# A change to a kernel

A Trainium2 kernel in Tile. Each change is traced through the code before it is run; then its result is given, and at the end why.

## The inputs

The reference program's inputs, by name, type and shape:

~~~text
x: float32 [16, 512, 512]
ctx_768: float32 [16, 120, 384]
g_xattn: float32 [1]
g_ffn: float32 [1]
L0_xattn_Wq: float32 [512, 512]
L0_xattn_bq: float32 [512]
L0_xattn_Wk: float32 [384, 512]
L0_xattn_bk: float32 [512]
L0_xattn_Wv: float32 [384, 512]
L0_xattn_bv: float32 [512]
L0_xattn_Wo: float32 [512, 512]
L0_xattn_bo: float32 [512]
L0_ffn_weight_q: int8 [512, 512]
L0_ffn_weight_scale: float32 [512]
L0_ffn_bias: float32 [512]
~~~

## The kernel

This version passes the check below.

~~~python
from contextlib import ExitStack
import concourse.bass as bass
import concourse.tile as tile
from concourse import mybir, bass_isa
from concourse.masks import make_identity
from concourse._compat import with_exitstack
FP = mybir.dt.float32
HP = mybir.dt.float16
I8 = mybir.dt.int8
I32 = mybir.dt.int32
AF = mybir.ActivationFunctionType
ALU = mybir.AluOpType
AX = mybir.AxisListType
PSUM = bass.MemoryType.PSUM
B, S, D, DC, KV = 16, 512, 512, 384, 120
NS = S // 128
NJ = 4
NG = 4
CQ = D // 128
CK = DC // 128
MAGIC = 12582912.0
PERIOD = 43.0
PBUFS = 4
XBUFS = 4
QSBUFS = 4
MSH = 2.0 ** -15
EXPMASK = 0x7F800000
@with_exitstack
def flamingo(ctx, tc, x, y, g_x, g_f, Wq, bq, Wk, bk, Wv, bv, Wo, bo, w8, wsc, fb, out):
    nc = tc.nc
    act, dve, pool, pe, sp = nc.scalar, nc.vector, nc.gpsimd, nc.tensor, nc.sync
    cp = ctx.enter_context(tc.tile_pool(name="const", bufs=1))
    xp = ctx.enter_context(tc.tile_pool(name="xp", bufs=XBUFS))
    fp = ctx.enter_context(tc.tile_pool(name="fp", bufs=2))
    ffp = ctx.enter_context(tc.tile_pool(name="ffp", bufs=4))
    hp = ctx.enter_context(tc.tile_pool(name="hp", bufs=1))
    qsp = ctx.enter_context(tc.tile_pool(name="qsp", bufs=QSBUFS))
    pp = ctx.enter_context(tc.tile_pool(name="pp", bufs=PBUFS))
    op = ctx.enter_context(tc.tile_pool(name="op", bufs=4))
    sm = ctx.enter_context(tc.tile_pool(name="sm", bufs=3))
    ps_s = ctx.enter_context(tc.tile_pool(name="ps_s", bufs=2, space=PSUM))
    ps_o = ctx.enter_context(tc.tile_pool(name="ps_o", bufs=1, space=PSUM))
    ps_g = ctx.enter_context(tc.tile_pool(name="ps_g", bufs=2, space=PSUM))
    x_v = x.rearrange("b (p s) d -> b p s d", s=NS)
    o_v = out.rearrange("b (p s) d -> b p s d", s=NS)
    xt = {}
    plan = []
    base = [0.0]
    def at(t, f, *args):
        plan.append((base[0] + t, len(plan), f, args))
    bias3 = cp.tile([128, 3, NJ], FP)
    gates = cp.tile([128, 2], FP)
    tg = cp.tile([128, 2], FP)
    mhalf = cp.tile([128, NS], FP)
    magic = cp.tile([128, 1], FP)
    ident = cp.tile([128, 128], HP)
    sel = cp.tile([KV, NG, 32], FP)
    ks = [cp.tile([97, NG, NJ, KV], HP, name=f"ks{i}") for i in range(2)]
    kd = cp.tile([128, NJ, NG, KV], HP)
    yhl = cp.tile([128, 2, DC], HP)
    part = cp.tile([128, 16], FP)
    stat = cp.tile([128, 8], FP)
    sall = cp.tile([128, 8], FP)
    p_q = cp.tile([128, 1], FP)
    s_q = cp.tile([128, 1], FP)
    bq4 = cp.tile([128, NJ], FP)
    pv = cp.tile([128, 6], FP)
    iv = cp.tile([128, 6], FP)
    s8 = cp.tile([128, 4], FP)
    ay = cp.tile([128, 1], FP)
    py64 = cp.tile([128, 1], FP)
    s_k = cp.tile([128, 1], FP)
    c_k = cp.tile([128, 1], FP)
    c_v = cp.tile([128, 1], FP)
    bks = cp.tile([128, NJ], FP)
    s_o = cp.tile([128, 1], FP)
    c_o = cp.tile([128, 1], FP)
    e_s = cp.tile([128, 1], FP)
    w_q = cp.tile([128, 2, CQ, D], HP)
    w_k = cp.tile([128, 2, CK, D], HP)
    w_v = cp.tile([128, 2, CK, D], HP)
    w_o = cp.tile([128, 2, CQ, D], HP)
    w_f = cp.tile([128, CQ * CQ, 128], HP)
    w_fv = w_f.rearrange("p (o i) n -> p i o n", i=CQ)
    bvb = cp.tile([KV, D], FP)
    bob = cp.tile([128, D], FP)
    wsb = cp.tile([128, D], FP)
    fbb = cp.tile([128, D], FP)
    s_y = s8[:, 3:4]
    def load_x(b):
        xt[b] = xp.tile([128, NS, D], FP, tag="x", name=f"x{b}")
        sp.dma_start(out=xt[b], in_=x_v[b])
    def amax(dst, src, ax):
        dve.tensor_reduce(dst, src, ax, ALU.max, apply_absolute_value=True)
    def pow2(dst, src):
        dve.tensor_scalar(dst, src, 1e-12, None, ALU.max)
        dve.tensor_single_scalar(dst.bitcast(I32), dst.bitcast(I32), EXPMASK, ALU.bitwise_and)
    def plan_S():
        wf = {}
        y_f = y.rearrange("b k d -> (b k d)").rearrange("(p f) -> p f", p=128)
        NYF = B * KV * DC // 128 // 6
        src = {"q": Wq, "k": Wk, "v": Wv}
        dst = {"q": w_q, "k": w_k, "v": w_v, "o": w_o}
        nch = {"q": CQ, "k": CK, "v": CK, "o": CQ}
        scl = {"q": s_q, "k": s8[:, 0:1], "v": s8[:, 1:2], "o": s8[:, 2:3]}
        rows = {"bv": (bvb, bv), "bo": (bob, bo), "ws": (wsb, wsc), "fb": (fbb, fb)}
        col = {"q": 0, "k": 2, "v": 4, "o": 6}
        def consts():
            pool.memset(mhalf, -0.5)
            pool.memset(magic, MAGIC)
            make_identity(nc, ident)
            pool.memset(sel, 0.0)
            for g in range(NG):
                pool.memset(sel[:, g].rearrange("p (a b) -> p a b", b=NG)[:, :, g : g + 1], 1.0)
            pool.memset(yhl, 0.0)
            pool.memset(kd, 0.0)
        def krow(i):
            pool.memset(ks[i][96:97], -(2.0 ** 15))
        def ld(w, i):
            n = min(2, nch[w] - 2 * i)
            if w == "o":
                wf[w, i] = hp.tile([128, 2, D], FP, tag=("oh", "ol")[i], name=f"wf{w}{i}")
                for j in range(NJ):
                    act.dma_start(
                        out=wf[w, i][32 * j : 32 * j + 32],
                        in_=Wo[128 * j + 64 * i : 128 * j + 64 * i + 64, :].rearrange("(g d) n -> d g n", d=32),
                    )
            else:
                wf[w, i] = pp.tile([128, 2, D], FP, tag="P", name=f"wf{w}{i}")
                act.dma_start(
                    out=wf[w, i][:, 0:n, :],
                    in_=src[w][256 * i : 256 * i + 128 * n, :].rearrange("(c p) n -> p c n", p=128),
                )
        def mx(w, i):
            n = min(2, nch[w] - 2 * i)
            amax(part[:, col[w] + i : col[w] + i + 1], wf[w, i][:, 0:n, :], AX.XY)
        def hi(w, i):
            n = min(2, nch[w] - 2 * i)
            act.activation(dst[w][:, 0, 2 * i : 2 * i + n, :], wf[w, i][:, 0:n, :], AF.Copy, scale=scl[w])
        def lo(w, i):
            n = min(2, nch[w] - 2 * i)
            dve.scalar_tensor_tensor(
                dst[w][:, 1, 2 * i : 2 * i + n, :], wf[w, i][:, 0:n, :], scl[w],
                dst[w][:, 0, 2 * i : 2 * i + n, :], ALU.mult, ALU.subtract,
            )
        def ldb():
            for i, v in enumerate((bq, bk, bv)):
                act.dma_start(out=bias3[:, i, :], in_=v.rearrange("(j p) -> p j", p=128))
        def ldg():
            act.dma_start(out=gates[:, 0:1], in_=g_x.partition_broadcast(128))
            act.dma_start(out=gates[:, 1:2], in_=g_f.partition_broadcast(128))
        def ldrow(w):
            d, v = rows[w]
            act.dma_start(out=d, in_=v.partition_broadcast(d.shape[0]))
        def gate():
            act.activation(tg, gates, AF.Tanh)
        def statq():
            amax(stat[:, 1:2], bias3[:, 0, :], AX.X)
            dve.tensor_tensor(stat[:, 0:1], part[:, 0:1], part[:, 1:2], ALU.max)
        def allq():
            pool.partition_all_reduce(sall[:, 0:2], stat[:, 0:2], 128, bass_isa.ReduceOp.max)
        def scaleq():
            dve.scalar_tensor_tensor(p_q, sall[:, 1:2], 1.0 / 512, sall[:, 0:1], ALU.mult, ALU.add)
            pow2(p_q, p_q)
            dve.reciprocal(s_q, p_q)
            dve.tensor_scalar(s_q, s_q, 8.0, None, ALU.mult)
            dve.tensor_scalar(bq4, bias3[:, 0, :], s_q, 4.0, ALU.mult, ALU.mult)
        def ldy(i):
            wf["y", i] = qsp.tile([128, NYF], FP, tag="qs", name=f"ys{i}")
            sp.dma_start(out=wf["y", i], in_=y_f[:, i * NYF : (i + 1) * NYF])
        def mxy(i):
            amax(part[:, 10 + i : 11 + i], wf["y", i], AX.X)
        def stats():
            amax(stat[:, 3:4], bias3[:, 1, :], AX.X)
            amax(stat[:, 5:6], bias3[:, 2, :], AX.X)
            for w in "kvo":
                c = col[w]
                dve.tensor_tensor(stat[:, c : c + 1], part[:, c : c + 1], part[:, c + 1 : c + 2], ALU.max)
            amax(stat[:, 7:8], part[:, 10:16], AX.X)
        def alls():
            pool.partition_all_reduce(sall[:, 2:8], stat[:, 2:8], 128, bass_isa.ReduceOp.max)
        def scales():
            dve.tensor_scalar(ay, sall[:, 7:8], float(DC), None, ALU.mult)
            dve.tensor_copy(pv[:, 0:1], sall[:, 2:3])
            dve.tensor_copy(pv[:, 1:2], sall[:, 4:5])
            dve.tensor_copy(pv[:, 2:4], sall[:, 6:8])
            dve.scalar_tensor_tensor(pv[:, 4:5], sall[:, 2:3], ay, sall[:, 3:4], ALU.mult, ALU.add)
            dve.scalar_tensor_tensor(pv[:, 5:6], sall[:, 4:5], ay, sall[:, 5:6], ALU.mult, ALU.add)
            pow2(pv, pv)
            dve.reciprocal(iv, pv)
            dve.tensor_scalar(s8, iv[:, 0:4], 8.0, None, ALU.mult)
            dve.tensor_scalar(py64, pv[:, 3:4], 1.0 / 64, None, ALU.mult)
            dve.tensor_scalar(s_k, iv[:, 4:5], 2.0 ** 9, None, ALU.mult)
            dve.scalar_tensor_tensor(c_k, pv[:, 0:1], py64, s_k, ALU.mult, ALU.mult)
            dve.tensor_scalar(bks, bias3[:, 1, :], s_k, None, ALU.mult)
        def scales2():
            dve.tensor_tensor(c_v, pv[:, 1:2], py64, ALU.mult)
            dve.tensor_scalar(s_o, iv[:, 5:6], 2.0 ** 13, None, ALU.mult)
            dve.scalar_tensor_tensor(
                e_s, pv[:, 4:5], (32.0 ** -0.5) / (32.0 * 512.0), p_q, ALU.mult, ALU.mult
            )
            dve.scalar_tensor_tensor(c_o, pv[:, 5:6], 2.0 ** -16, pv[:, 2:3], ALU.mult, ALU.mult)
            dve.tensor_tensor(c_o, c_o, tg[:, 0:1], ALU.mult)
        def gated(w, i):
            act.activation(rows[w][0], rows[w][0], AF.Copy, scale=tg[:, i : i + 1])
        def ldf():
            wf["f"] = pp.tile([128, CQ * D // 4], I32, tag="P", name="w8t")
            act.dma_start(
                out=wf["f"].rearrange("p (c n) -> p c n", c=CQ), in_=w8.rearrange("(c p) n -> p c n", p=128)
            )
        def castf():
            wf["h"] = pp.tile([128, CQ * D], HP, tag="P", name="w8h")
            act.activation(wf["h"], wf["f"].bitcast(I8), AF.Copy)
        def trf():
            sp.dma_start_transpose(w_f, wf["h"])
        t = -86
        at(t, load_x, 0)
        at(t, ld, "q", 0)
        at(t + 0.7, ld, "q", 1)
        at(t + 0.7, consts)
        at(t + 1.3, ldb)
        at(t + 3, ldg)
        at(t + 4, gate)
        for i in range(6):
            at(t + 1 + 1.7 * i, ldy, i)
            at(t + 11 + 1.7 * i, mxy, i)
        for i in range(2):
            at(t + 4.5 + i, ld, "k", i)
            at(t + 7.5 + i, mx, "q", i)
            at(t + 14.1 + i, hi, "q", i)
            at(t + 15.2 + i, lo, "q", i)
            at(t + 17.5 + 1.2 * i, mx, "k", i)
            at(t + 16.5 + i, ld, "v", i)
            at(t + 21.4 + 1.2 * i, mx, "v", i)
            at(t + 17.7 + i, ld, "o", i)
            at(t + 23.5 + 1.2 * i, mx, "o", i)
            at(t + 30 + i, hi, "k", i)
            at(t + 30.8 + i, lo, "k", i)
            at(t + 34 + i, hi, "v", i)
            at(t + 34.8 + i, lo, "v", i)
            at(t + 40 + i, hi, "o", i)
            at(t + 40.8 + i, lo, "o", i)
            at(t + 6 + 2 * i, krow, i)
        at(t + 10, statq)
        at(t + 10.5, allq)
        at(t + 12, scaleq)
        at(t + 25.5, stats)
        at(t + 26.5, alls)
        at(t + 27.5, scales)
        at(t + 31.5, scales2)
        at(t + 20, ldrow, "bv")
        at(t + 20.7, ldrow, "bo")
        at(t + 21.4, ldrow, "ws")
        at(t + 22, ldrow, "fb")
        at(t + 36, gated, "bo", 0)
        at(t + 37, gated, "ws", 1)
        at(t + 38, gated, "fb", 1)
        at(t + 35, ldf)
        at(t + 42, castf)
        at(t + 50, trf)
    def rstd_of(mv, tagp, n):
        ve = sm.tile([128, n], FP, tag=tagp + "ve", name="ve")
        pool.tensor_scalar(ve, mv[:, :, 1], 1e-5, None, ALU.add)
        r0 = sm.tile([128, n], FP, tag=tagp + "r0", name="r0")
        pool.tensor_tensor(r0, ve, mhalf[:, 0:n], ALU.pow)
        t = sm.tile([128, n], FP, tag=tagp + "t", name="t")
        pool.tensor_tensor(t, r0, r0, ALU.mult)
        pool.tensor_tensor(t, t, ve, ALU.mult)
        pool.tensor_scalar(t, t, -0.5, 1.5, ALU.mult, ALU.add)
        return r0, t
    xT, V, QS, qhl, OT = {}, {}, {}, {}, {}
    def plan_A(b):
        box = {}
        def stats(s):
            if box.get("st") is None:
                box["st"] = sm.tile([128, NS, 6], FP, tag="st1", name="st1")
                box["mv"] = sm.tile([128, NS, 2], FP, tag="mv1", name="mv1")
            dve.bn_stats(box["st"][:, s, :], xt[b][:, s, :])
            dve.bn_aggr(box["mv"][:, s, :], box["st"][:, s, :])
        def scal1():
            box["rt"] = rstd_of(box["mv"], "a", NS)
        def scal2():
            box["r4"] = sm.tile([128, NS], FP, tag="r4", name="r4")
            dve.scalar_tensor_tensor(box["r4"], box["rt"][0], 4.0, box["rt"][1], ALU.mult, ALU.mult)
            box["m4"] = sm.tile([128, NS], FP, tag="m4", name="m4")
            dve.scalar_tensor_tensor(box["m4"], box["mv"][:, :, 0], -1.0, box["r4"], ALU.mult, ALU.mult)
        def norm(s):
            box["xf", s] = ffp.tile([128, D], FP, tag="f", name="xf")
            act.activation(
                box["xf", s], xt[b][:, s, :], AF.Identity,
                bias=box["m4"][:, s : s + 1], scale=box["r4"][:, s : s + 1],
            )
        def high(s):
            if box.get("xh") is None:
                box["xh"] = hp.tile([128, NS, D], HP, tag="xh", name="xh")
            act.activation(box["xh"][:, s, :], box["xf", s], AF.Copy)
        def low(s):
            if box.get("xl") is None:
                box["xl"] = hp.tile([128, NS, D], HP, tag="xl", name="xl")
            pool.tensor_tensor(box["xl"][:, s, :], box["xf", s], box["xh"][:, s, :], ALU.subtract)
        def addb():
            pool.dma_start(out=xt[b], in_=bob.unsqueeze(1).to_broadcast([128, NS, D]), accum_op=ALU.add)
        def tr(i):
            t = hp.tile([128, NS * CQ, 128], HP, tag=f"xT{i}", name=f"xT{i}")
            sp.dma_start_transpose(t, box[("xh", "xl")[i]].rearrange("p s d -> p (s d)"))
            xT[b, i] = t.rearrange("d (s c) p -> d c s p", c=CQ)
        if b:
            at(-60, load_x, b)
        for s in range(NS):
            at(-40 + 0.7 * s, stats, s)
        at(-37, scal1)
        at(-35.6, scal2)
        for s in range(NS):
            at(-35.4 + 1.6 * s, norm, s)
            at(-34.9 + 1.6 * s, high, s)
            at(-34.3 + 1.6 * s, low, s)
        at(-9, addb)
        at(-28.9, tr, 0)
        at(-27.2, tr, 1)
    def plan_K(b):
        i = b % 2
        box = {}
        def ld():
            box["y"] = hp.tile([KV, DC], FP, tag="y", name="yt")
            sp.dma_start(out=box["y"], in_=y[b])
        def yhigh():
            act.activation(yhl[0:KV, 0, :], box["y"], AF.Copy, scale=s_y[0:KV])
        def ylow():
            dve.scalar_tensor_tensor(
                yhl[0:KV, 1, :], box["y"], s_y[0:KV], yhl[0:KV, 0, :], ALU.mult, ALU.subtract
            )
        def tr():
            box["yT"] = hp.tile([128, 2, CK, 128], HP, tag="yT", name="yT")
            sp.dma_start_transpose(
                box["yT"].rearrange("d h c p -> d (h c) p"), yhl.rearrange("p h d -> p (h d)")
            )
        def kproj():
            yT = box["yT"]
            pk = ps_g.tile([128, NJ, KV], FP, tag="g", name="pk")
            for j in range(NJ):
                n = 0
                for c in range(CK):
                    for (wi, yi) in ((0, 0), (0, 1), (1, 0)):
                        pe.matmul(
                            pk[:, j, :], w_k[:, wi, c, 128 * j : 128 * j + 128], yT[:, yi, c, 0:KV],
                            start=n == 0, stop=n == 3 * CK - 1,
                        )
                        n += 1
            box["pk"] = pk
        def kfull():
            box["kf"] = hp.tile([128, NJ, KV], FP, tag="kf", name="kf")
            dve.scalar_tensor_tensor(
                box["kf"], box["pk"], c_k, bks.unsqueeze(2).to_broadcast([128, NJ, KV]),
                ALU.mult, ALU.add,
            )
        def khigh():
            box["kh"] = hp.tile([128, NJ, KV], HP, tag="kh", name="kh")
            act.activation(box["kh"], box["kf"], AF.Copy)
        def klow():
            box["kl"] = hp.tile([128, NJ, KV], HP, tag="kl", name="kl")
            pool.tensor_tensor(box["kl"], box["kf"], box["kh"], ALU.subtract)
        def dkd(g):
            r = slice(32 * g, 32 * g + 32)
            act.activation(kd[r, :, g, :], box["kf"][r], AF.Copy)
        def dks(g):
            r = slice(32 * g, 32 * g + 32)
            sp.dma_start(out=ks[i][0:32, g], in_=box["kh"][r])
            sp.dma_start(out=ks[i][32:64, g], in_=box["kh"][r])
            sp.dma_start(out=ks[i][64:96, g], in_=box["kl"][r])
        def vproj():
            yT = box["yT"]
            box["pv"] = pvv = ps_g.tile([KV, D], FP, tag="g", name="pvv")
            n = 0
            for c in range(CK):
                for (yi, wi) in ((0, 0), (0, 1), (1, 0)):
                    pe.matmul(
                        pvv, yT[:, yi, c, 0:KV], w_v[:, wi, c, :], start=n == 0, stop=n == 3 * CK - 1
                    )
                    n += 1
        def vfull():
            V[b] = fp.tile([KV, D], FP, tag="V", name="V")
            dve.scalar_tensor_tensor(V[b], box["pv"], c_v[0:KV], bvb, ALU.mult, ALU.add)
        at(-66, ld)
        at(-50, yhigh)
        at(-49.3, ylow)
        at(-48.5, tr)
        at(-40.5, kproj)
        at(-38.3, kfull)
        at(-37.6, khigh)
        at(-37, klow)
        for g in range(NG):
            at(-36.9 + 0.7 * g, dkd, g)
            at(-26 + 2 * g, dks, g)
        at(-7.0, vproj)
        at(-5.0, vfull)
    def plan_Q(b):
        box = {}
        def proj(j):
            box["p", j] = pq = ps_g.tile([128, S], FP, tag="g", name="pq")
            n = 0
            for c in range(CQ):
                for (wi, xi) in ((0, 0), (0, 1), (1, 0)):
                    pe.matmul(
                        pq.rearrange("p (s t) -> p s t", t=128),
                        w_q[:, wi, c, 128 * j : 128 * j + 128], xT[b, xi][:, c],
                        start=n == 0, stop=n == 3 * CQ - 1,
                    )
                    n += 1
        def high(j):
            if qhl.get(b) is None:
                qhl[b] = fp.tile([128, NJ, S], HP, tag="qh", name="qh")
            act.activation(qhl[b][:, j, :], box["p", j], AF.Identity, bias=bq4[:, j : j + 1])
        def low(j):
            if box.get("ql") is None:
                box["ql"] = hp.tile([128, NJ, S], HP, tag="xl", name="ql")
            dve.scalar_tensor_tensor(
                box["ql"][:, j, :], box["p", j], bq4[:, j : j + 1], qhl[b][:, j, :],
                ALU.add, ALU.subtract,
            )
        def qs_of(g):
            if QS.get((b, g)) is None:
                QS[b, g] = qsp.tile([97, NJ, S], HP, tag="qs", name=f"qs{b}_{g}")
            return QS[b, g]
        def stack(g):
            t = qs_of(g)
            r = slice(32 * g, 32 * g + 32)
            sp.dma_start(out=t[0:32], in_=qhl[b][r])
            sp.dma_start(out=t[32:64], in_=box["ql"][r])
            sp.dma_start(out=t[64:96], in_=qhl[b][r])
        def mx(j, s, n):
            if n == 2:
                pm = ps_s.tile([128, 2, 512], FP, tag="s", name="pm")
            else:
                pm = ps_g.tile([128, 1, 512], FP, tag="g", name="pm")
            box["m", j, s] = pm
            for k in range(n):
                pe.matmul(pm[:, k, 0 : NG * KV], qhl[b][:, j, 128 * (s + k) : 128 * (s + k) + 128],
                          kd[:, j], start=True, stop=True)
        def red(j, s, n):
            if box.get("M") is None:
                box["M"] = sm.tile([128, NS, NG, NJ], FP, tag="M", name="M")
            pm = box["m", j, s][:, :, 0 : NG * KV].rearrange("p s (g k) -> p s g k", k=KV)
            dve.tensor_reduce(box["M"][:, s : s + n, :, j], pm, AX.X, ALU.max)
        def mh():
            box["Mh"] = sm.tile([128, NS, NG * NJ], HP, tag="Mh", name="Mh")
            dve.tensor_scalar(box["Mh"], box["M"].rearrange("p s g j -> p s (g j)"), MSH, None, ALU.mult)
        def mt():
            box["pmt"] = pmt = ps_g.tile([16, S], FP, tag="g", name="pmt")
            for s in range(NS):
                pe.matmul(pmt[:, 128 * s : 128 * s + 128], box["Mh"][:, s, :], ident, start=True, stop=True)
        def me():
            box["mT"] = hp.tile([16, S], HP, tag="mT", name="mT")
            act.activation(box["mT"], box["pmt"], AF.Copy)
        def row(g):
            sp.dma_start(out=qs_of(g)[96:97], in_=box["mT"][4 * g : 4 * g + 4, :])
        for j in range(NJ):
            t = -24.6 + 2.7 * j
            at(t, proj, j)
            at(t + 2.7, high, j)
            at(t + 3.3, low, j)
            n = 2 if j < 2 else 1
            for s in range(0, NS, n):
                at(-21 + 1.05 * (NS * j + s), mx, j, s, n)
                at(-20.65 + 1.05 * (NS * j + s), red, j, s, n)
        for g in range(NG):
            at(-13 + 2 * g, stack, g)
            at(-3.2 + 0.66 * g, row, g)
        at(-4.4, mh)
        at(-4.2, mt)
        at(-3.8, me)
    def plan_D(b):
        i = b % 2
        last = b == B - 1
        cols = [slice(0, S // 2), slice(S // 2, S)] if last else [slice(0, S)]
        box = {}
        P = {}
        def sc(g, h):
            box["s", g, h] = pss = ps_s.tile([KV, 2, S], FP, tag="s", name="pss")
            for k in range(2):
                j = 2 * h + k
                pe.matmul(pss[:, k, :], ks[i][:, g, j, :], QS[b, g][:, j, :], start=True, stop=True)
        def ex(g, h):
            P[g, h] = pp.tile([KV, 2, S], FP, tag="P", name="P")
            act.activation(P[g, h], box["s", g, h], AF.Exp, scale=e_s[0:KV])
        def av(g):
            if box.get("den") is None:
                box["den"] = ps_o.tile([128, S], FP, tag="den", name="den")
            box["o"] = po = ps_o.tile([128, S], FP, tag="o", name="po")
            for j in range(NJ):
                r = slice(32 * j, 32 * j + 32)
                pe.matmul(po[r], V[b][:, 128 * j + 32 * g : 128 * j + 32 * g + 32],
                          P[g, j // 2][:, j % 2, :], start=True, stop=True, tile_position=(0, 32 * j))
            for j in range(NJ):
                r = slice(32 * j, 32 * j + 32)
                pe.matmul(box["den"][r], sel[:, g, :], P[g, j // 2][:, j % 2, :],
                          start=g == 0, stop=g == NG - 1, tile_position=(0, 32 * j))
        def ev(g):
            box["u", g] = op.tile([128, S], FP, tag="ou", name="ou")
            act.activation(box["u", g], box["o"], AF.Copy, scale=s_o)
        def rec(c):
            if box.get("rc") is None:
                box["rc"] = hp.tile([128, S], FP, tag="rc", name="rc")
            dve.reciprocal(box["rc"][:, cols[c]], box["den"][:, cols[c]])
        def shuf(g, c):
            box["R", g, c] = ffp.tile([128, D], FP, tag="f", name="R")[:, 0 : S // len(cols)]
            dve.stream_shuffle(box["R", g, c], box["rc"][:, cols[c]], [g] * 32)
        def mul(g, c):
            u = box["u", g][:, cols[c]]
            eng = dve if last else pool
            eng.tensor_tensor(u, u, box["R", g, c], ALU.mult)
        def high(g, c):
            if OT.get((b, 0)) is None:
                OT[b, 0] = hp.tile([128, NG, S], HP, tag="oh", name="oh")
            act.activation(OT[b, 0][:, g, cols[c]], box["u", g][:, cols[c]], AF.Copy)
        def low(g, c):
            if OT.get((b, 1)) is None:
                OT[b, 1] = hp.tile([128, NG, S], HP, tag="ol", name="ol")
            pool.tensor_tensor(
                OT[b, 1][:, g, cols[c]], box["u", g][:, cols[c]], OT[b, 0][:, g, cols[c]], ALU.subtract
            )
        for g in range(NG):
            for h in range(2):
                t = 1.5 + 2.05 * (2 * g + h)
                at(t, sc, g, h)
                at(t + 0.6, ex, g, h)
            at(t + 1.5, av, g)
            at(t + 3.5, ev, g)
        for c in range(len(cols)):
            at(19 + 6 * c, rec, c)
            for g in range(NG):
                at(22.4 + 0.65 * g + 6 * c, shuf, g, c)
                at((23.0, 24.1, 26.4, 28.7)[g] + 6 * c, mul, g, c)
                at((24.3, 25.4, 27.7, 30.0)[g] + 6 * c, high, g, c)
                at((25.3, 27.6, 29.9, 31.0)[g] + 6 * c, low, g, c)
    def plan_W(b):
        box = {}
        last = b == B - 1
        units = [(0,), (1,), (2,), (3,)] if last else [(0, 1), (2, 3)]
        slots = units if last else [(0, 1, 2, 3)]
        def span(ss):
            return slice(ss[0], ss[-1] + 1)
        def wo(p, g):
            if g == 0:
                box["w", p] = ps_s.tile([128, 2, D], FP, tag="s", name="pw")
            for k, s in enumerate(units[p]):
                for n, (oi, wi) in enumerate(((0, 0), (0, 1), (1, 0))):
                    pe.matmul(box["w", p][:, k, :], OT[b, oi][:, g, 128 * s : 128 * s + 128],
                              w_o[:, wi, g, :], start=g == 0 and n == 0, stop=g == NG - 1 and n == 2)
        def res(p):
            x1 = xt[b][:, span(units[p]), :]
            w = box["w", p][:, 0 : len(units[p]), :]
            dve.scalar_tensor_tensor(x1, w, c_o, x1, ALU.mult, ALU.add)
        def st2(s):
            if box.get("st") is None:
                for k, n in (("st", 6), ("mv", 2)):
                    box[k] = sm.tile([128, NS, n], FP, tag=k + "2", name=k)
                for k in ("am", "nm", "r", "qs", "a", "xs"):
                    box[k] = sm.tile([128, NS], FP, tag=k + "2", name=k)
            dve.bn_stats(box["st"][:, s, :], xt[b][:, s, :])
            dve.bn_aggr(box["mv"][:, s, :], box["st"][:, s, :])
        def neg(p):
            q = span(units[p])
            pool.tensor_scalar(box["nm"][:, q], box["mv"][:, q, 0], -1.0, None, ALU.mult)
        def cen(s):
            if box.get("xc") is None:
                box["xc"] = hp.tile([128, NS, D], FP, tag="xc", name="xc")
            act.activation(box["xc"][:, s, :], xt[b][:, s, :], AF.Identity, bias=box["nm"][:, s : s + 1])
        def mxa(s):
            amax(box["am"][:, s : s + 1], box["xc"][:, s, :], AX.X)
        def addb():
            pool.dma_start(out=xt[b], in_=fbb.unsqueeze(1).to_broadcast([128, NS, D]), accum_op=ALU.add)
        def scal1(k):
            q = span(slots[k])
            r0, t = rstd_of(box["mv"][:, q], "w", len(slots[k]))
            pool.tensor_tensor(box["r"][:, q], r0, t, ALU.mult)
        def scal2(k):
            q = span(slots[k])
            a = box["a"][:, q]
            dve.tensor_tensor(a, box["am"][:, q], box["r"][:, q], ALU.mult)
            dve.tensor_scalar(a, a, 1e-6, None, ALU.max)
            ra = sm.tile([128, NS], FP, tag="ra", name="ra")[:, q]
            dve.reciprocal(ra, a)
            dve.scalar_tensor_tensor(box["qs"][:, q], ra, 127.0, box["r"][:, q], ALU.mult, ALU.mult)
        def scal3(k):
            q = span(slots[k])
            pool.tensor_scalar(box["xs"][:, q], box["a"][:, q], 1.0 / 127.0, None, ALU.mult)
        def quant(s):
            xc = box["xc"]
            act.activation(xc[:, s, :], xc[:, s, :], AF.Identity, bias=magic, scale=box["qs"][:, s : s + 1])
        def integ(s):
            if box.get("q") is None:
                box["q"] = hp.tile([128, NS, D], HP, tag="xq", name="xq")
            dve.tensor_scalar(box["q"][:, s, :], box["xc"][:, s, :], MAGIC, None, ALU.subtract)
        def tr(k):
            if box.get("T") is None:
                box["T"] = hp.tile([128, NS * CQ, 128], HP, tag="xqT", name="xqT")
            ss = slots[k]
            sp.dma_start_transpose(
                box["T"][:, CQ * ss[0] : CQ * (ss[-1] + 1), :],
                box["q"][:, span(ss), :].rearrange("p s d -> p (s d)"),
            )
        def ffn(s):
            box["f", s] = pf = ps_g.tile([128, D], FP, tag="g", name="pf")
            for c in range(CQ):
                pe.matmul(pf.rearrange("p (o n) -> p o n", n=128), box["T"][:, s * CQ + c, :],
                          w_fv[:, c], start=c == 0, stop=c == CQ - 1)
        def deq(s):
            box["t", s] = ffp.tile([128, D], FP, tag="f", name="t")
            dve.scalar_tensor_tensor(
                box["t", s], box["f", s], box["xs"][:, s : s + 1], wsb, ALU.mult, ALU.mult
            )
        def fin(s):
            x1 = xt[b][:, s, :]
            eng = dve if last else pool
            eng.tensor_tensor(x1, box["t", s], x1, ALU.add)
        def store(k):
            q = span(slots[k])
            sp.dma_start(out=o_v[b, :, q, :], in_=xt[b][:, q, :])
        z = 10 if last else 0
        for p in range(len(units)):
            w = 11.2 / len(units)
            for g in range(NG):
                at(29 + z + w * p + w / 4 * g, wo, p, g)
            at(36 + z + 13.6 / len(units) * p, res, p)
        for s in range(NS):
            t = 37.3 + 6.8 * (s // 2) + 0.7 * (s % 2) + 2 * z
            at(t, st2, s)
            for p, u in enumerate(units):
                if u[-1] == s:
                    at(t + 0.8, neg, p)
            at(t + 1.6, cen, s)
            at(t + 2.3, mxa, s)
            at(2 * z + 48.4 + 0.72 * s, quant, s)
            at(2 * z + 49.2 + 0.72 * s, integ, s)
            at(2 * z + 56.5 + 1.7 * s, ffn, s)
            at(2 * z + 57.5 + 1.7 * s, deq, s)
            at(2 * z + 58.3 + 1.7 * s, fin, s)
        at(2 * z + 48.5, addb)
        for k in range(len(slots)):
            at(2 * z + 46.0 + 0.6 * k, scal1, k)
            at(2 * z + 47.6 + 0.6 * k, scal2, k)
            at(2 * z + 48.2 + 0.6 * k, scal3, k)
            at(2 * z + 52.2 + 0.6 * k, tr, k)
            at(2 * z + 66 + 0.6 * k, store, k)
    plan_S()
    for b in range(B):
        base[0] = PERIOD * b
        for p in (plan_A, plan_K, plan_Q, plan_D, plan_W):
            p(b)
    for _, _, f, args in sorted(plan, key=lambda p: p[:2]):
        f(*args)
_INS = [
    "x", "ctx_768", "g_xattn", "g_ffn", "L0_xattn_Wq", "L0_xattn_bq", "L0_xattn_Wk", "L0_xattn_bk",
    "L0_xattn_Wv", "L0_xattn_bv", "L0_xattn_Wo", "L0_xattn_bo", "L0_ffn_weight_q",
    "L0_ffn_weight_scale", "L0_ffn_bias",
]
def build(nc, args):
    with tile.TileContext(nc) as tc, tc.manual_schedule():
        flamingo(tc, *args)
def kernel(**inputs):
    import numpy as _np
    import concourse.bacc as _bacc
    from concourse.bass_utils import run_bass_kernel_spmd as _run
    nc = _bacc.Bacc("TRN2", target_bir_lowering=False, num_devices=1)
    arrays, args = {}, []
    for name in _INS:
        a = _np.ascontiguousarray(inputs[name])
        if a.dtype.itemsize == 1:
            a = a.view(_np.int32)
        arrays[f"in_{name}_dram"] = a
        args.append(
            nc.dram_tensor(f"in_{name}_dram", a.shape, mybir.dt.from_np(a.dtype), kind="ExternalInput").ap()
        )
    args.append(nc.dram_tensor("out_0_dram", (B, S, D), FP, kind="ExternalOutput").ap())
    build(nc, args)
    r = _run(nc, [arrays], core_ids=[0])
    return r.results[0]["out_0_dram"]
~~~

## The check

Each version is built for the chip and then run in the instruction-level simulator with its race detector on. The run must end, and the outputs must be finite and agree with the reference within bounds. A version can fail by a data race, a semaphore race, a deadlock, NaN or inf, wrong values, a read of memory that it has not written, or a refusal by the build. The simulator fills memory that was never written with NaN and refuses most reads of bytes that still belong to an earlier tile. Tile gives a tile its slot at its first write; tiles of one tag take their slots in the order in which the code first writes them, while other ready work may be reordered; a deadlock over slots is found when the kernel is built.

## Change 1, to the kernel above

~~~diff
--- before.py
+++ after.py
@@ -86,7 +86,7 @@
     bob = cp.tile([128, D], FP)
     wsb = cp.tile([128, D], FP)
     fbb = cp.tile([128, D], FP)
-    s_y = s8[:, 3:4]
+    s_y = s8[:, 1:2]
     def load_x(b):
         xt[b] = xp.tile([128, NS, D], FP, tag="x", name=f"x{b}")
         sp.dma_start(out=xt[b], in_=x_v[b])
@@ -98,11 +98,11 @@
     def plan_S():
         wf = {}
         y_f = y.rearrange("b k d -> (b k d)").rearrange("(p f) -> p f", p=128)
-        NYF = B * KV * DC // 128 // 6
+        NYF = y.shape[0] * KV * DC // 128 // 6
         src = {"q": Wq, "k": Wk, "v": Wv}
         dst = {"q": w_q, "k": w_k, "v": w_v, "o": w_o}
         nch = {"q": CQ, "k": CK, "v": CK, "o": CQ}
-        scl = {"q": s_q, "k": s8[:, 0:1], "v": s8[:, 1:2], "o": s8[:, 2:3]}
+        scl = {"q": s_q, "k": s8[:, 0:1], "v": s8[:, 2:3], "o": s8[:, 3:4]}
         rows = {"bv": (bvb, bv), "bo": (bob, bo), "ws": (wsb, wsc), "fb": (fbb, fb)}
         col = {"q": 0, "k": 2, "v": 4, "o": 6}
         def consts():
@@ -126,7 +126,12 @@
                         in_=Wo[128 * j + 64 * i : 128 * j + 64 * i + 64, :].rearrange("(g d) n -> d g n", d=32),
                     )
             else:
-                wf[w, i] = pp.tile([128, 2, D], FP, tag="P", name=f"wf{w}{i}")
+                if w != "v":
+                    wf[w, i] = pp.tile([128, 2, D], FP, tag="P", name=f"wf{w}{i}")
+                else:
+                    if wf.get("v") is None:
+                        wf["v"] = hp.tile([128, NS, D], FP, tag="xc", name="wfv")
+                    wf[w, i] = wf["v"][:, 2 * i : 2 * i + 2, :]
                 act.dma_start(
                     out=wf[w, i][:, 0:n, :],
                     in_=src[w][256 * i : 256 * i + 128 * n, :].rearrange("(c p) n -> p c n", p=128),
@@ -134,14 +139,18 @@
         def mx(w, i):
             n = min(2, nch[w] - 2 * i)
             amax(part[:, col[w] + i : col[w] + i + 1], wf[w, i][:, 0:n, :], AX.XY)
+        def scl_w(w, i):
+            n = min(2, nch[w] - 2 * i)
+            act.activation(wf[w, i][:, 0:n, :], wf[w, i][:, 0:n, :], AF.Copy, scale=scl[w])
         def hi(w, i):
             n = min(2, nch[w] - 2 * i)
-            act.activation(dst[w][:, 0, 2 * i : 2 * i + n, :], wf[w, i][:, 0:n, :], AF.Copy, scale=scl[w])
+            act.activation(dst[w][:, 0, 2 * i : 2 * i + n, :], wf[w, i][:, 0:n, :], AF.Copy)
         def lo(w, i):
             n = min(2, nch[w] - 2 * i)
-            dve.scalar_tensor_tensor(
-                dst[w][:, 1, 2 * i : 2 * i + n, :], wf[w, i][:, 0:n, :], scl[w],
-                dst[w][:, 0, 2 * i : 2 * i + n, :], ALU.mult, ALU.subtract,
+            eng = dve if w == "q" else pool
+            eng.tensor_tensor(
+                dst[w][:, 1, 2 * i : 2 * i + n, :], wf[w, i][:, 0:n, :],
+                dst[w][:, 0, 2 * i : 2 * i + n, :], ALU.subtract,
             )
         def ldb():
             for i, v in enumerate((bq, bk, bv)):
@@ -170,93 +179,111 @@
             sp.dma_start(out=wf["y", i], in_=y_f[:, i * NYF : (i + 1) * NYF])
         def mxy(i):
             amax(part[:, 10 + i : 11 + i], wf["y", i], AX.X)
-        def stats():
+        def pair(c, w):
+            dve.tensor_tensor(stat[:, c : c + 1], part[:, col[w] : col[w] + 1],
+                              part[:, col[w] + 1 : col[w] + 2], ALU.max)
+        def statk():
             amax(stat[:, 3:4], bias3[:, 1, :], AX.X)
-            amax(stat[:, 5:6], bias3[:, 2, :], AX.X)
-            for w in "kvo":
-                c = col[w]
-                dve.tensor_tensor(stat[:, c : c + 1], part[:, c : c + 1], part[:, c + 1 : c + 2], ALU.max)
-            amax(stat[:, 7:8], part[:, 10:16], AX.X)
-        def alls():
-            pool.partition_all_reduce(sall[:, 2:8], stat[:, 2:8], 128, bass_isa.ReduceOp.max)
-        def scales():
-            dve.tensor_scalar(ay, sall[:, 7:8], float(DC), None, ALU.mult)
-            dve.tensor_copy(pv[:, 0:1], sall[:, 2:3])
-            dve.tensor_copy(pv[:, 1:2], sall[:, 4:5])
-            dve.tensor_copy(pv[:, 2:4], sall[:, 6:8])
-            dve.scalar_tensor_tensor(pv[:, 4:5], sall[:, 2:3], ay, sall[:, 3:4], ALU.mult, ALU.add)
-            dve.scalar_tensor_tensor(pv[:, 5:6], sall[:, 4:5], ay, sall[:, 5:6], ALU.mult, ALU.add)
-            pow2(pv, pv)
-            dve.reciprocal(iv, pv)
-            dve.tensor_scalar(s8, iv[:, 0:4], 8.0, None, ALU.mult)
-            dve.tensor_scalar(py64, pv[:, 3:4], 1.0 / 64, None, ALU.mult)
-            dve.tensor_scalar(s_k, iv[:, 4:5], 2.0 ** 9, None, ALU.mult)
+            pair(2, "k")
+            amax(stat[:, 4:5], part[:, 10:16], AX.X)
+        def allk():
+            pool.partition_all_reduce(sall[:, 2:5], stat[:, 2:5], 128, bass_isa.ReduceOp.max)
+        def scalek():
+            dve.tensor_copy(pv[:, 0:2], sall[:, 2:5:2])
+            dve.tensor_scalar(ay, sall[:, 4:5], float(DC), None, ALU.mult)
+            dve.scalar_tensor_tensor(pv[:, 2:3], sall[:, 2:3], ay, sall[:, 3:4], ALU.mult, ALU.add)
+            pow2(pv[:, 0:3], pv[:, 0:3])
+            dve.reciprocal(iv[:, 0:3], pv[:, 0:3])
+            dve.tensor_scalar(s8[:, 0:2], iv[:, 0:2], 8.0, None, ALU.mult)
+        def scalek2():
+            dve.tensor_scalar(py64, pv[:, 1:2], 1.0 / 64, None, ALU.mult)
+            dve.tensor_scalar(s_k, iv[:, 2:3], 2.0 ** 9, None, ALU.mult)
             dve.scalar_tensor_tensor(c_k, pv[:, 0:1], py64, s_k, ALU.mult, ALU.mult)
             dve.tensor_scalar(bks, bias3[:, 1, :], s_k, None, ALU.mult)
-        def scales2():
-            dve.tensor_tensor(c_v, pv[:, 1:2], py64, ALU.mult)
+            dve.scalar_tensor_tensor(
+                e_s, pv[:, 2:3], (32.0 ** -0.5) / (32.0 * 512.0), p_q, ALU.mult, ALU.mult
+            )
+        def statv():
+            amax(stat[:, 6:7], bias3[:, 2, :], AX.X)
+            pair(5, "v")
+            pair(7, "o")
+        def allv():
+            pool.partition_all_reduce(sall[:, 5:8], stat[:, 5:8], 128, bass_isa.ReduceOp.max)
+        def scalev():
+            dve.tensor_copy(pv[:, 3:5], sall[:, 5:8:2])
+            dve.scalar_tensor_tensor(pv[:, 5:6], sall[:, 5:6], ay, sall[:, 6:7], ALU.mult, ALU.add)
+            pow2(pv[:, 3:6], pv[:, 3:6])
+            dve.reciprocal(iv[:, 3:6], pv[:, 3:6])
+            dve.tensor_scalar(s8[:, 2:4], iv[:, 3:5], 8.0, None, ALU.mult)
+        def scalev2():
+            dve.tensor_tensor(c_v, pv[:, 3:4], py64, ALU.mult)
             dve.tensor_scalar(s_o, iv[:, 5:6], 2.0 ** 13, None, ALU.mult)
-            dve.scalar_tensor_tensor(
-                e_s, pv[:, 4:5], (32.0 ** -0.5) / (32.0 * 512.0), p_q, ALU.mult, ALU.mult
-            )
-            dve.scalar_tensor_tensor(c_o, pv[:, 5:6], 2.0 ** -16, pv[:, 2:3], ALU.mult, ALU.mult)
+            dve.scalar_tensor_tensor(c_o, pv[:, 5:6], 2.0 ** -16, pv[:, 4:5], ALU.mult, ALU.mult)
             dve.tensor_tensor(c_o, c_o, tg[:, 0:1], ALU.mult)
         def gated(w, i):
             act.activation(rows[w][0], rows[w][0], AF.Copy, scale=tg[:, i : i + 1])
         def ldf():
-            wf["f"] = pp.tile([128, CQ * D // 4], I32, tag="P", name="w8t")
+            wf["f"] = hp.tile([128, 2 * D], I32, tag="xq", name="w8t")[:, 0 : CQ * D // 4]
             act.dma_start(
                 out=wf["f"].rearrange("p (c n) -> p c n", c=CQ), in_=w8.rearrange("(c p) n -> p c n", p=128)
             )
         def castf():
-            wf["h"] = pp.tile([128, CQ * D], HP, tag="P", name="w8h")
+            wf["h"] = hp.tile([128, CQ * D], HP, tag="xqT", name="w8h")
             act.activation(wf["h"], wf["f"].bitcast(I8), AF.Copy)
         def trf():
             sp.dma_start_transpose(w_f, wf["h"])
-        t = -86
+        t = -66
         at(t, load_x, 0)
-        at(t, ld, "q", 0)
-        at(t + 0.7, ld, "q", 1)
-        at(t + 0.7, consts)
-        at(t + 1.3, ldb)
-        at(t + 3, ldg)
-        at(t + 4, gate)
+        for i in range(2):
+            at(t + 0.1 + 0.5 * i, ld, "q", i)
+        at(t + 1.2, ldb)
         for i in range(6):
-            at(t + 1 + 1.7 * i, ldy, i)
-            at(t + 11 + 1.7 * i, mxy, i)
+            at(t + 1.5 + 0.6 * i, ldy, i)
+        at(t + 1, consts)
         for i in range(2):
-            at(t + 4.5 + i, ld, "k", i)
-            at(t + 7.5 + i, mx, "q", i)
-            at(t + 14.1 + i, hi, "q", i)
-            at(t + 15.2 + i, lo, "q", i)
-            at(t + 17.5 + 1.2 * i, mx, "k", i)
-            at(t + 16.5 + i, ld, "v", i)
-            at(t + 21.4 + 1.2 * i, mx, "v", i)
-            at(t + 17.7 + i, ld, "o", i)
-            at(t + 23.5 + 1.2 * i, mx, "o", i)
-            at(t + 30 + i, hi, "k", i)
-            at(t + 30.8 + i, lo, "k", i)
-            at(t + 34 + i, hi, "v", i)
-            at(t + 34.8 + i, lo, "v", i)
-            at(t + 40 + i, hi, "o", i)
-            at(t + 40.8 + i, lo, "o", i)
-            at(t + 6 + 2 * i, krow, i)
-        at(t + 10, statq)
-        at(t + 10.5, allq)
-        at(t + 12, scaleq)
-        at(t + 25.5, stats)
-        at(t + 26.5, alls)
-        at(t + 27.5, scales)
-        at(t + 31.5, scales2)
-        at(t + 20, ldrow, "bv")
-        at(t + 20.7, ldrow, "bo")
-        at(t + 21.4, ldrow, "ws")
-        at(t + 22, ldrow, "fb")
-        at(t + 36, gated, "bo", 0)
-        at(t + 37, gated, "ws", 1)
-        at(t + 38, gated, "fb", 1)
-        at(t + 35, ldf)
-        at(t + 42, castf)
+            at(t + 5 + 0.5 * i, ld, "k", i)
+            at(t + 7.5 + 0.5 * i, ld, "v", i)
+            at(t + 9 + 1.9 * i, ld, "o", i)
+        at(t + 13, ldg)
+        for i, w in enumerate(("bv", "bo", "fb", "ws")):
+            at(t + 14 + 0.6 * i, ldrow, w)
+        at(t + 17, ldf)
+        for i in range(2):
+            at(t + 5 + 1.8 * i, krow, i)
+            at(t + 8.7 + 1.1 * i, mx, "q", i)
+            at(t + 12.8 + 1.1 * i, scl_w, "q", i)
+            at(t + 13.2 + 1.1 * i, hi, "q", i)
+            at(t + 15.2 + 1.1 * i, lo, "q", i)
+            at(t + 21.3 + 1.1 * i, mx, "k", i)
+            at(t + 25 + i, scl_w, "k", i)
+            at(t + 25.6 + i, hi, "k", i)
+            at(t + 26.5 + i, lo, "k", i)
+            at(t + 25 + i, mx, "v", i)
+            at(t + 28 + i, mx, "o", i)
+            at(t + 33 + i, scl_w, "v", i)
+            at(t + 33.5 + i, hi, "v", i)
+            at(t + 34 + i, lo, "v", i)
+            at(t + 37 + i, scl_w, "o", i)
+            at(t + 37.5 + i, hi, "o", i)
+            at(t + 38 + i, lo, "o", i)
+        at(t + 11, statq)
+        at(t + 11.2, allq)
+        at(t + 11.7, scaleq)
+        for i in range(6):
+            at(t + (12.7, 13.8, 14.9, 18, 19.1, 20.2)[i], mxy, i)
+        at(t + 23, statk)
+        at(t + 23.3, allk)
+        at(t + 23.7, scalek)
+        at(t + 24.7, scalek2)
+        at(t + 30.5, statv)
+        at(t + 31, allv)
+        at(t + 31.4, scalev)
+        at(t + 32, gate)
+        at(t + 32.3, scalev2)
+        at(t + 42, gated, "bo", 0)
+        at(t + 43, gated, "ws", 1)
+        at(t + 44, gated, "fb", 1)
+        at(t + 45, castf)
         at(t + 50, trf)
     def rstd_of(mv, tagp, n):
         ve = sm.tile([128, n], FP, tag=tagp + "ve", name="ve")
~~~

### Trace

1. The hunks, in order.
   - `s_y` moves from column 3 to column 1 of `s8`.
   - `NYF` uses `y.shape[0]` in place of `B`.
   - `scl` for v and o moves to columns 2 and 3 of `s8`.
   - `ld("v", i)` takes one tile of `hp` tag "xc" instead of two of `pp` tag "P".
   - `scl_w` is new and scales fp32 weights in place on the scalar engine. `hi` loses its scale. `lo` becomes a subtract, on gpsimd except for q.
   - `stats`/`alls`/`scales`/`scales2` are split into k and v groups, with new columns in `stat`, `sall`, `pv`, `iv` and `s8`.
   - `ldf` moves to tag "xq" and `castf` to tag "xqT".
   - The setup plan starts at `t = -66` instead of -86, with new offsets.

2. `NYF`: y has 16 batches, so 16*120*384/128/6 = 960 as before. Six slices of 960 fill 5760 columns, and each ys tile is 3840 bytes, under the 4096 of a [97, 4, 512] fp16 tile. Unchanged.

3. Do the new columns agree? `pair(2, "k")` reads part 2 and 3. stat 3 is bk, and stat 4 is the y maximum over part 10 to 15. `allk` reduces 2:5. `sall[:, 2:5:2]` picks columns 2 and 4, so pv 0 = k, pv 1 = y, and pv 2 = k*ay + bk. Then s8 0 = k and s8 1 = y, matching `s_y = s8[:, 1:2]`. For the second group, `pair(5, "v")` and `pair(7, "o")` fill 5 and 7, and 6 is bv. `sall[:, 5:8:2]` picks 5 and 7, so pv 3 = v, pv 4 = o, pv 5 = v*ay + bv, s8 2 = v and s8 3 = o. `c_v` uses pv 3, `c_o` uses pv 5 and pv 4, `e_s` uses pv 2, and `s_o` uses iv 5. All columns agree.

4. Does the in-place scale alter the split? `scl_w` multiplies by a power of two (the exponent mask, the reciprocal, times 8), which is exact in fp32 here. `hi` casts that value and `lo` subtracts the cast from it. This equals the old multiply-and-subtract. gpsimd works only on SBUF here, and the Trainium skill forbids it PSUM. Closed.

5. New tags. Tag "xc" is [128, 4, 512] fp32 in both uses, and v uses chunks 0, 1 and then 2 with n = 1. Tag "xq" is 4096 bytes in both uses, and so is "xqT". v's last reads come at t+35 = -31, while `cen(0)` comes at 38.9. The `trf` read of "xqT" at -16 precedes `tr` at 52.2. Tag "P" now holds q0, q1, k0 and k1, exactly four slots, and is next taken by `ex` at 2.1. No growth and no slot trouble.

6. Slots of tag "qs", four of them: `ldy(4)` at t+3.9 on sync waits for `mxy(0)` at t+12.7. The vector queue before it holds `mx` on q, `statq` and `scaleq`. These need loads from the act queue and `allq` on gpsimd after memsets; none of them needs sync entries behind `ldy(4)`. `ldy(5)` waits for `mxy(1)`, and `mxy(4)` comes later. No cycle arises here.

7. The start time moved by 20 while `plan_K` did not change. The functions are called in the order of `sorted(plan, key=lambda p: p[:2])`, so a consumer at a smaller time is emitted before its producer. The question: is each setup value emitted before the first batch reads it? For b = 0, `base[0]` is 0, so the times in `plan_K` are absolute.

8. `yhigh` is planned at `at(-50, yhigh)` and runs `act.activation(yhl[0:KV, 0, :], box["y"], AF.Copy, scale=s_y[0:KV])`. It reads `s8[:, 1:2]`. The only writer of that column is `dve.tensor_scalar(s8[:, 0:2], iv[:, 0:2], 8.0, None, ALU.mult)` in `scalek`, at t+23.7 = -42.3. So the read is emitted 7.7 units before the write. The old plan had `scales` at -86+27.5 = -58.5, ahead of -50.

9. Does anything else write `s8` earlier? `scalev` writes columns 2:4 at t+31.4 = -34.6. The tile is a `cp` tile with no memset; `consts` sets `mhalf`, `magic`, `ident`, `sel`, `yhl` and `kd` only. At -50 no write to `s8` exists at all, so dependency tracking has nothing to make `yhigh` wait for. It can only order `scalek` after that read. `ylow` at -49.3 reads the same column, and `tr` at -48.5 then transposes the result.

10. The same test on other consumers. `kproj` at -40.5 reads `w_k[:, wi, c, ...]`. Its writers `hi("k", i)` come at t+25.6 = -40.4 and -39.4, and `lo("k", i)` at -39.5 and -38.5. All are emitted after `kproj`, so the K projection of batch 0 also reads unwritten `w_k`. `kfull` at -38.3 reads `c_k` and `bks`, written at -41.3, in order.

11. The rest holds. `w_q` is finished by -49.7 against `proj` at -24.6. `w_v` is finished by -31 against `vproj` at -7. `c_v` at -33.7 precedes `vfull` at -5. `bob` is gated at -24 and added at -9. `castf` at -21 and `trf` at -16 precede `ffn` at 56.5.

12. Weighing. The renumbering, the tags and the slots all hold. The fault that decides is the read of `s8[:, 1:2]` by `yhigh` for batch 0 before any instruction has written it, certain on every schedule because the emission order itself is wrong. `w_k` in `kproj` follows it. NaN in the values would only be the consequence of that read. The forecast is a read of memory that was never written.

Verdict before the run: it reads memory that it has not written, or goes out of bounds (chance of passing: 3 in 100).

### Result

The version read memory that it had not written, or went out of bounds.

~~~text
RuntimeError: Attempt to read data for sbuf tensor w_k_123 (id: 36) accessed memory that's uninitialized
~~~

## Trying a fix

Step 10 found the read that the message names: `w_k_123` is `w_k`, read by `kproj` at -40.5 before `hi` and `lo` write it. Step 8 holds for `s8` too. Both come from `t = -66`; the start must be below -73.7.

~~~diff
--- before.py
+++ after.py
@@ -233,5 +233,5 @@
         def trf():
             sp.dma_start_transpose(w_f, wf["h"])
-        t = -66
+        t = -76
         at(t, load_x, 0)
         for i in range(2):
~~~

With `t = -76`, `scalek` stands at -52.3, before `yhigh` at -50, and the last `lo` of k at -48.5, before `kproj` at -40.5. The later setup also precedes its readers: `trf` is at -26. The new interleaving of queues is the risk, but `ldy(4)` at -72.1 waits only for `mxy(0)` at -63.3, whose predecessors need no later sync entry. Tile sizes stay the same. A hidden fault in the regrouped setup remains possible but unlikely. Chance of passing: 89 in 100.

The patched version passed the check.

The run confirms that `t = -76` passes; the patched version was not run on a chip. The patch cures the fault, since the writers of `s8` and `w_k` are now emitted before the batch 0 reads. It keeps the regrouped setup but gives up 10 of the 20 units by which the change delayed the start. `scalek` stands 2.3 units ahead of `yhigh`. Moving batch 0's steps in `plan_K` later was the other place to mend.

## Why change 1 failed

The plan is run in sorted order of time, and a read emitted before its writer has nothing to wait for. In the original kernel `t = -86` protected these reads: `scales` stood at -58.5 and the last `lo("k", i)` at -54.2.

A chip would be harmed (not run): by the code the matmul takes whatever bytes lie in SBUF, and nothing orders the load of the weights after the writes.

The trace in hindsight. Steps 7 and 10 decide the case: step 7 supplies the rule and step 10 the read that was reported.

Step 12 names the `s8` read as the deciding one and puts `w_k` second, but the run reported `w_k`. The early read of `s8[:, 1:2]` in steps 8 and 9 is correct in emission order, -50 against -42.3, though the run did not report it.

The patched version keeps the columns and tags that steps 3 and 5 accepted, and it passed.

To carry over. When a change moves the start time of a block in a time-sorted plan, compare each writer's new time with the first reader's unmoved time, since a read emitted before its write does not wait for that write. List stationary weights of early matmuls among those reads.
